# A change to a kernel

A Trainium2 kernel in Tile. Each change is traced through the code before it is run; then its result is given, and at the end why.

## The reference

~~~python
import numpy as np
import jax
import jax.numpy as jnp
def _softmax(x, axis=-1):
    return jax.nn.softmax(x, axis=axis)
def _gelu(x):
    return jax.nn.gelu(x, approximate=True)
def _silu(x):
    return jax.nn.silu(x)
def _sigmoid(x):
    return jax.nn.sigmoid(x)
def _layernorm(x, axis=-1, eps=1e-05):
    m = jnp.mean(x, axis=axis, keepdims=True)
    v = jnp.var(x, axis=axis, keepdims=True)
    return (x - m) / jnp.sqrt(v + eps)
def _scatter_add(tgt, idx, src, axis=0):
    return tgt.at[idx].add(src)
def _segment_sum(src, seg, n):
    return jax.ops.segment_sum(src, seg, n)
kernel_name = 'mk_xattn_seq_d1_seqx_r2_f32fa6'
def setup_inputs(seed: int=0):
    np.random.seed(seed)
    _w = jnp.asarray
    def _rec_inputs():
        import jax
        import jax.numpy as jnp
        _rk = jax.random.key(seed)
        x = -0.0001548 + 1 * jax.random.normal(jax.random.fold_in(_rk, 1), (2, 2048, 640), jnp.float32)
        _lenS = 2048 - jax.random.randint(jax.random.fold_in(_rk, 7), (2,), 0, max(1, 2048 // 4) + 1, jnp.int32)
        _lenS2 = 128 - jax.random.randint(jax.random.fold_in(_rk, 8), (2,), 0, max(1, 128 // 4) + 1, jnp.int32)
        _ctx_768P = jax.random.normal(jax.random.fold_in(_rk, 11), (2, 16, 384), jnp.float32)
        _ctx_768c = jax.random.dirichlet(jax.random.fold_in(_rk, 511), 0.3 * jnp.ones((16,), jnp.float32), (2, 128))
        _ctx_768t = jnp.einsum('bsk,bkd->bsd', _ctx_768c, _ctx_768P)
        _ctx_768t = _ctx_768t * jax.lax.rsqrt(jnp.mean(jnp.square(_ctx_768t)) + 1e-12) * 0.953939
        ctx_768 = 0.00141353 + 0.998943 * (_ctx_768t + 0.3 * jax.random.normal(jax.random.fold_in(_rk, 611), (2, 128, 384), jnp.float32))
        return (x, ctx_768)
    x, ctx_768 = _rec_inputs()
    def _L0_xattn_setup():
        import jax, jax.numpy as jnp
        import numpy as np
        HEADS = 8
        NUM_TOKENS = 4
        CROSS_ATTENTION_DIM = 384
        def _mha(q, k, v, heads=HEADS):
            B, Sq, H = q.shape
            Sk = k.shape[1]
            d = H // heads
            qh = q.reshape(B, Sq, heads, d).transpose(0, 2, 1, 3)
            kh = k.reshape(B, Sk, heads, d).transpose(0, 2, 1, 3)
            vh = v.reshape(B, Sk, heads, d).transpose(0, 2, 1, 3)
            scores = jnp.einsum('bhqd,bhkd->bhqk', qh, kh) * jnp.asarray(d, q.dtype) ** (-0.5)
            probs = jax.nn.softmax(scores, axis=-1)
            out = jnp.einsum('bhqk,bhkd->bhqd', probs, vh)
            return out.transpose(0, 2, 1, 3).reshape(B, Sq, H)
        key = jax.random.key(seed)
        ks = jax.random.split(key, 10)
        B, S, H, CAD, T = (4, 512, 640, CROSS_ATTENTION_DIM, NUM_TOKENS)
        sc = 0.02
        return {'hidden_states': jax.random.normal(ks[0], (B, S, H), jnp.float32), 'encoder_hidden_states': jax.random.normal(ks[1], (B, 77 + T, CAD), jnp.float32), 'Wq': jax.random.normal(ks[2], (H, H), jnp.float32) * sc, 'Wk': jax.random.normal(ks[3], (CAD, H), jnp.float32) * sc, 'Wv': jax.random.normal(ks[4], (CAD, H), jnp.float32) * sc, 'Wq_ca': jax.random.normal(ks[5], (T, H), jnp.float32) * sc, 'Wk_ca': jax.random.normal(ks[6], (CAD, H), jnp.float32) * sc, 'Wv_ca': jax.random.normal(ks[7], (CAD, H), jnp.float32) * sc, 'Wout': jax.random.normal(ks[8], (H, H), jnp.float32) * sc, 'b_out': jnp.zeros((H,), jnp.float32)}
    _L0_xattn_all = _L0_xattn_setup()
    _L0_xattn_in = {k: v for k, v in _L0_xattn_all.items() if k in ('Wq', 'Wk', 'Wv', 'Wq_ca', 'Wk_ca', 'Wv_ca', 'Wout', 'b_out')}
    del _L0_xattn_all
    return {'x': x, 'ctx_768': ctx_768, 'L0_xattn_Wq': _L0_xattn_in['Wq'], 'L0_xattn_Wk': _L0_xattn_in['Wk'], 'L0_xattn_Wv': _L0_xattn_in['Wv'], 'L0_xattn_Wq_ca': _L0_xattn_in['Wq_ca'], 'L0_xattn_Wk_ca': _L0_xattn_in['Wk_ca'], 'L0_xattn_Wv_ca': _L0_xattn_in['Wv_ca'], 'L0_xattn_Wout': _L0_xattn_in['Wout'], 'L0_xattn_b_out': _L0_xattn_in['b_out']}
def reference(x, ctx_768, L0_xattn_Wq, L0_xattn_Wk, L0_xattn_Wv, L0_xattn_Wq_ca, L0_xattn_Wk_ca, L0_xattn_Wv_ca, L0_xattn_Wout, L0_xattn_b_out):
    import jax
    import jax.numpy as jnp
    def _L0_xattn_ref(hidden_states, encoder_hidden_states, Wq, Wk, Wv, Wq_ca, Wk_ca, Wv_ca, Wout, b_out):
        import jax, jax.numpy as jnp
        import numpy as np
        HEADS = 8
        NUM_TOKENS = 4
        CROSS_ATTENTION_DIM = 384
        def _mha(q, k, v, heads=HEADS):
            B, Sq, H = q.shape
            Sk = k.shape[1]
            d = H // heads
            qh = q.reshape(B, Sq, heads, d).transpose(0, 2, 1, 3)
            kh = k.reshape(B, Sk, heads, d).transpose(0, 2, 1, 3)
            vh = v.reshape(B, Sk, heads, d).transpose(0, 2, 1, 3)
            scores = jnp.einsum('bhqd,bhkd->bhqk', qh, kh) * jnp.asarray(d, q.dtype) ** (-0.5)
            probs = jax.nn.softmax(scores, axis=-1)
            out = jnp.einsum('bhqk,bhkd->bhqd', probs, vh)
            return out.transpose(0, 2, 1, 3).reshape(B, Sq, H)
        residual = hidden_states
        unet_size = residual.shape[1]
        end_pos = encoder_hidden_states.shape[1] - NUM_TOKENS
        enc = encoder_hidden_states[:, :end_pos, :]
        ca = encoder_hidden_states[:, end_pos:, :]
        query = hidden_states @ Wq
        keyt = enc @ Wk
        valt = enc @ Wv
        hs = _mha(query, keyt, valt)
        ca_q1 = jnp.einsum('btc,th->bch', ca, Wq_ca)
        indices = np.linspace(0, CROSS_ATTENTION_DIM - 1, unet_size).astype(np.int64)
        ca_q1 = ca_q1[:, indices, :]
        ca_hs1 = _mha(ca_q1, residual, residual)
        ca_q2 = ca_hs1 @ Wq
        ca_k2 = ca @ Wk_ca
        ca_v2 = ca @ Wv_ca
        ca_hs2 = _mha(ca_q2, ca_k2, ca_v2)
        out = hs + ca_hs2
        out = out @ Wout + b_out
        out = out + residual
        return out
    x = _L0_xattn_ref(x, ctx_768, L0_xattn_Wq, L0_xattn_Wk, L0_xattn_Wv, L0_xattn_Wq_ca, L0_xattn_Wk_ca, L0_xattn_Wv_ca, L0_xattn_Wout, L0_xattn_b_out)
    return x
_drawn_inputs = setup_inputs
def setup_inputs(seed=0):
    import zlib
    import numpy as np
    out = dict(_drawn_inputs(seed))
    spreads = {'L0_xattn_b_out': (0.0, 0.1)}
    factors = {'L0_xattn_Wq': 7.813, 'L0_xattn_Wk': 7.767, 'L0_xattn_Wq_ca': 8.0, 'L0_xattn_Wk_ca': 8.0}
    for name, (base, spread) in spreads.items():
        noise = np.random.default_rng([zlib.crc32(name.encode()), seed]).standard_normal(out[name].shape)
        drawn = base * np.exp(spread * noise) if base else spread * noise
        out[name] = jnp.asarray(drawn.astype(out[name].dtype))
    for name, factor in factors.items():
        out[name] = (out[name] * factor).astype(out[name].dtype)
    return out
~~~

## The kernel

This version passes the check below. Parts that the changes do not touch are left out, as marked.

~~~python
from contextlib import ExitStack
import concourse.bass as bass
import concourse.tile as tile
from concourse import mybir
from concourse.masks import make_identity
from concourse._compat import with_exitstack
F32 = mybir.dt.float32
AF = mybir.ActivationFunctionType
ALU = mybir.AluOpType
AX = mybir.AxisListType
P = 128
HEADS = 8
T = 4
WITHIN = "within"
class TensorInOrder:
    def __init__(self, tc):
        self.tc, self.us = tc, 0.0
    def matmul(self, out, lhsT, rhs, **kw):
        ins = self.tc.nc.tensor.matmul(out, lhsT, rhs, **kw)
        self.tc.keep_in_program_order(ins)
        n = 1
        for size in rhs.shape[1:]:
            n *= size
        if min(lhsT.shape[0], lhsT.shape[1]) <= 32:
            self.us += (n / 1.2 + 97) / 2e3
        elif min(lhsT.shape[0], lhsT.shape[1]) <= 64:
            self.us += (n / 1.2 + 54) / 1e3
        else:
            self.us += 2 * max(n / 1.2, 109) / 1e3
    def transpose(self, out, in_, ident):
        ins = self.tc.nc.tensor.transpose(out, in_, ident)
        self.tc.keep_in_program_order(ins)
        self.us += 0.109
class Fill:
    def __init__(self, done, *parts):
        self.done, self.parts, self.open, self.us = done, list(parts), False, 0.0
    def add(self, *parts):
        self.parts += parts
    def blocked(self):
        return not self.parts or any(
            not w() if callable(w) else w not in self.done
            for w in getattr(self.parts[0], "needs", ())
        )
    def step(self, pe):
        if self.blocked():
            return False
        before = pe.us
        at = next(self.parts[0], self)
        self.us += pe.us - before
        self.open = at is WITHIN
        if at is self:
            self.parts.pop(0)
        return True
class Stage:
    def __init__(self, done, what, gen, *needs):
        self.done, self.what, self.gen, self.needs = done, what, gen, needs
    def __iter__(self):
        return self
    def __next__(self):
        self.needs = ()
        try:
            return next(self.gen)
        except StopIteration:
            self.done.add(self.what)
            raise
class Slots:
    def __init__(self, done, pool, number):
        self.done, self.pool = done, pool
        self.users = [set() for _ in range(number)]
    def free(self, n):
        return lambda: sum(u <= self.done for u in self.users) >= n
    def tile(self, shape, name, users):
        at = next(i for i, u in enumerate(self.users) if u <= self.done)
        self.users[at] = set(users)
        return self.pool.tile(shape, F32, tag=f"slot{at}", name=name)
class Mix:
    def __init__(self, pe, *fills):
        self.pe, self.fills, self.at = pe, [[f, w, f.us] for f, w in fills], None
    def step(self):
        if self.at is not None and self.at.open:
            return self.at.step(self.pe)
        for f, w, us in sorted(self.fills, key=lambda x: (x[0].us - x[2]) / x[1]):
            if f.step(self.pe):
                self.at = f
                return True
        return False
    def run(self, us=None):
        while us is None or us > 0:
            before = self.pe.us
            if not self.step():
                return 0.0
            if us is not None:
                us -= self.pe.us - before
        return us
    def until(self, done, what):
        while what not in done:
            for f, _, _ in self.fills:
                if any(getattr(p, "what", None) == what for p in f.parts):
                    while self.at is not None and self.at is not f and self.at.open:
                        self.at.step(self.pe)
                    self.at = f
                    if not f.step(self.pe):
                        assert what in done or self.step(), what
                    break
            else:
                assert what in done, what
@with_exitstack
def kernel_body(
# ... lines 109 to 121 left out
):
    nc = tc.nc
    pe = TensorInOrder(tc)
    B, S, H = x.shape
    NTOK, CAD = enc.shape[1], enc.shape[2]
    NK = NTOK - T
    D = H // HEADS
    NCH = H // P
    NCC = CAD // P
    NST = S // P
    NSB = S // 512
    HALF = H // 2
    SCALE = float(D) ** -0.5
    NUM, DEN = CAD - 1, S - 1
    T1 = T - 1
    Y = HEADS * T1
    D2 = 2 * D
    R = D2 - P
    G = 32
    ONE = Y + T
    const = ctx.enter_context(tc.tile_pool(name="const", bufs=1))
    xrow = ctx.enter_context(tc.tile_pool(name="xrow", bufs=3))
    xqp = ctx.enter_context(tc.tile_pool(name="xqp", bufs=1))
    hbm = ctx.enter_context(tc.tile_pool(name="hbm", bufs=2, space=bass.MemoryType.DRAM))
    done = set()
    slots = Slots(done, xqp, NSB + 1)
    ps_m = ctx.enter_context(tc.tile_pool(name="ps_m", bufs=3, space=bass.MemoryType.PSUM))
    ps_a = ctx.enter_context(tc.tile_pool(name="ps_a", bufs=1, space=bass.MemoryType.PSUM))
    matmul = pe.matmul
    transpose = pe.transpose
    ps_turns = [ps_m]
    ps_turn = [0]
    def mm_tile(name, pool=None):
        if pool is None:
            pool = ps_turns[ps_turn[0] % len(ps_turns)]
            ps_turn[0] += 1
        return pool.tile([P, 512], F32, tag="mm", name=name)
    on = ["A"]
    turn = [0]
    def evacuate(dst, src):
        turn[0] += 1
        if on[0][turn[0] % len(on[0])] == "A":
            nc.scalar.copy(dst, src)
        else:
            nc.vector.tensor_copy(dst, src)
    ident = const.tile([P, P], F32, name="ident")
    make_identity(nc, ident)
    def band(t, pattern, width, base=0):
        nc.gpsimd.memset(t, 1.0)
        nc.gpsimd.affine_select(
            out=t, in_=t, compare_op=ALU.is_ge, fill=0.0,
            base=base, pattern=pattern, channel_multiplier=1,
        )
        nc.gpsimd.affine_select(
            out=t, in_=t, compare_op=ALU.is_ge, fill=0.0,
            base=width - 1 - base, pattern=[[-a, n] for a, n in pattern], channel_multiplier=-1,
        )
    side = const.tile([P, 2], F32, name="side")
    band(side, [[-D, 2]], D)
    quarter = const.tile([P, 4], F32, name="quarter")
    band(quarter, [[-R, 4]], R)
    halves = const.tile([P, 2], F32, name="halves")
    nc.gpsimd.tensor_tensor(halves, quarter[:, :2], quarter[:, 2:], ALU.add)
    ones4 = const.tile([P, 4], F32, name="ones4")
    band(ones4, [[-G, 4]], 1, -ONE)
    ones = const.tile([P, 1], F32, name="ones")
    nc.vector.tensor_reduce(ones, ones4, AX.X, ALU.add)
    VH = 2 * R
    VR = D - VH
    side2 = const.tile([P, 2], F32, name="side2")
    band(side2, [[-VH, 2]], VH)
    eighth = const.tile([P, HEADS], F32, name="eighth")
    band(eighth, [[-VR, HEADS]], VR)
    s2f = const.tile([P, NCC, HEADS, T], F32, name="s2f")
    nc.gpsimd.memset(s2f, 0.0)
    wq_sb = const.tile([P, NCH, H], F32, name="wq_sb")
    wq4 = const.tile([P, NCH, P], F32, name="wq4")
    wout_sb = const.tile([P, NCH, H], F32, name="wout_sb")
    bias_sb = const.tile([P, H], F32, name="bias_sb")
    wyz = const.tile([P, B, 4, 2, G], F32, name="wyz")
    wyz4 = const.tile([P, B, 4, G], F32, name="wyz4")
    nc.gpsimd.memset(wyz, 0.0)
    nc.gpsimd.memset(wyz4, 0.0)
    kpad = const.tile([P, B, 3 * 4, NK], F32, name="kpad")
    vpad = [const.tile([P, HEADS, VH + 2 * VR], F32, name=f"vpad_{b}") for b in range(B)]
    y_sb = const.tile([P, NST, HEADS, G], F32, name="y_sb")
    w2_sb = const.tile([B * HEADS * T, H], F32, name="w2_sb")
    p2pad = const.tile([P, NCC, B, HEADS, T], F32, name="p2pad")
    cap = ctx.enter_context(tc.tile_pool(name="cap", bufs=1))
    small = ctx.enter_context(tc.tile_pool(name="small", bufs=3))
    sp_stack = ExitStack()
    sp = sp_stack.enter_context(tc.tile_pool(name="setup", bufs=1))
    STEPS = P * NUM // DEN + 1
    steps = sp.tile([P, NST, STEPS], F32, name="steps")
    nc.gpsimd.memset(steps, 1.0)
    first = sp.tile([P, NST], F32, name="first")
    for st in range(NST):
        q0 = st * P * NUM // DEN
        nc.vector.memset(first[:, st : st + 1], float(q0))
        nc.gpsimd.affine_select(
            out=steps[:, st], in_=steps[:, st], compare_op=ALU.is_ge, fill=0.0,
            base=NUM * P * st - DEN * (q0 + 1), pattern=[[-DEN, STEPS]], channel_multiplier=NUM,
        )
    counted = sp.tile([P, NST], F32, name="counted")
    nc.vector.tensor_reduce(counted, steps, AX.X, ALU.add)
    nc.vector.tensor_tensor(counted, counted, first, ALU.add)
    query = const.tile([P, NST], mybir.dt.uint32, name="query")
    nc.vector.tensor_copy(query, counted)
    ctx_sb = sp.tile([NTOK, B, CAD], F32, name="ctx_sb")
    nc.sync.dma_start(ctx_sb, enc.rearrange("b t c -> t b c"))
    wqca_sb = sp.tile([T, H], F32, name="wqca_sb")
    nc.sync.dma_start(wqca_sb, Wq_ca)
    def by_chunk(t):
        g = t.rearrange("p (c d) -> p c d", c=4)
        return g[:, :, :P], g[:, :, P:]
    def load_x(b, st, name):
        t = xrow.tile([P, H], F32, tag="x", name=f"{name}_{b}_{st}")
        nc.sync.dma_start(t, x[b, st * P : (st + 1) * P, :])
        return t
    def block_rows(name):
        return xrow.tile([P, 4 * H], F32, tag="xz", name=name, bufs=1)
    ca0 = const.tile([P, 2, CAD], F32, name="ca0")
    def load_ca(b):
        nc.gpsimd.memset(ca0, 0.0)
        for g in range(4):
            for u in range(2):
                row = G * g + Y
                nc.gpsimd.dma_start(ca0[row : row + T, u, :], enc[b, NK:, :])
    load_ca(0)
    def load_grouped(dst, w):
        nc.sync.dma_start(dst[:, :4, :], w.rearrange("(c r) n -> r c n", c=4)[:P])
        for g in range(4):
            nc.sync.dma_start(dst[R * g : R * (g + 1), 4, :], w[D2 * g + P : D2 * (g + 1), :])
    w_c = {}
    def load_w(name, w):
        w_c[name] = sp.tile([P, NCC, H], F32, tag="w", name=f"w_{name}", bufs=3)
        nc.sync.dma_start(w_c[name], w.rearrange("(c p) n -> p c n", p=P))
    rows_of = block_rows("xz").rearrange("p (k n) -> p k n", k=4)
    for st in range(4):
# ... lines 261 to 268 left out
    def columns(t, last):
        nc.vector.tensor_copy(
            last.rearrange("p n (g d) -> p n g d", g=4),
            t.rearrange("p n (g d) -> p n g d", g=4)[:, :, :, P:],
        )
        return lambda i, c: t[:, i, D2 * c : D2 * c + P] if c < 4 else last[:, i, :]
    ctxT = sp.tile([P, NCC, B, NTOK], F32, name="ctxT")
    caT = sp.tile([P, NCC, B * T], F32, name="caT")
    wqcaT = sp.tile([P, NCH, T], F32, name="wqcaT")
    def setup_first():
        for cc in range(NCC):
            pt = mm_tile(f"pt_ctx_{cc}")
            for b in range(B):
                transpose(
                    pt[:, b * NTOK : (b + 1) * NTOK], ctx_sb[:, b, cc * P : (cc + 1) * P], ident
                )
            evacuate(ctxT[:, cc, :, :].rearrange("p b t -> p (b t)"), pt[:, : B * NTOK])
        nc.vector.tensor_copy(
            caT.rearrange("p c (b t) -> p c b t", b=B), ctxT[:, :, :, NK:]
        )
        pw = mm_tile("pt_wqca")
        rest = sp.tile([T, P], F32, name="wqca_rest")
        nc.vector.tensor_copy(rest.rearrange("p (g d) -> p g d", g=4), by_chunk(wqca_sb)[1])
        for c in range(NCH):
            src = wqca_sb[:, D2 * c : D2 * c + P] if c < 4 else rest
            transpose(pw[:, c * T : (c + 1) * T], src, ident[:T, :T])
        nc.vector.tensor_copy(wqcaT.rearrange("p c t -> p (c t)"), pw[:, : NCH * T])
        spread_yz(wqcaT.rearrange("p (c x) t -> p c x t", x=1).to_broadcast([P, NCH, B, T]), Y)
    def spread_yz(w, k0):
        k1 = k0 + w.shape[3]
        for b in range(B):
            for j in range(2):
                nc.vector.tensor_scalar(
                    wyz[:, b, :, j, k0:k1], w[:, :4, b, :], side[:, j : j + 1], None, ALU.mult
                )
                nc.vector.tensor_scalar(
                    wyz4[:, b, 2 * j + 1, k0:k1], w[:, 4, b, :], halves[:, j : j + 1], None,
                    ALU.mult,
                )
    wq_of = columns(wq_sb, wq4)
    def setup_a2():
        mask = sp.tile([P, NCH, HEADS], F32, tag="mask", name="mask")
        nc.gpsimd.memset(mask, 0.0)
        for c in range(4):
            nc.gpsimd.tensor_copy(mask[:, c, 2 * c : 2 * c + 2], side)
        nc.gpsimd.tensor_copy(mask[:, 4, :].rearrange("p (g j) -> p g j", j=2)[:, :, 1], quarter)
        kca_of = columns(w_c["kca"], sp.tile([P, NCC, P], F32, tag="w4", name="kca4"))
        p2 = mm_tile("p2_kca")
        for c in range(NCH):
            for cc in range(NCC):
                matmul(
                    p2[:, c * B * T : (c + 1) * B * T],
                    kca_of(cc, c),
                    caT[:, cc, :],
                    start=(cc == 0),
                    stop=(cc == NCC - 1),
                )
        yield 4.0
        load_w("vca", Wv_ca)
        flat = sp.tile([P, NCH, B, T], F32, name="flat_kca")
        nc.vector.tensor_copy(flat.rearrange("p c b t -> p (c b t)"), p2[:, : NCH * B * T])
        diff = sp.tile([P, NCH, B, T1], F32, name="diff_kca")
        nc.vector.tensor_tensor(
            diff, flat[:, :, :, 1:], flat[:, :, :, :1].to_broadcast([P, NCH, B, T1]), ALU.subtract
        )
        blk = sp.tile([P, NCH, B, HEADS, T1], F32, tag="blk", name="blk_kca")
        for b in range(B):
            nc.vector.tensor_tensor(
                blk[:, :, b, :, :],
                diff[:, :, b, :].unsqueeze(2).to_broadcast([P, NCH, HEADS, T1]),
                mask.unsqueeze(3).to_broadcast([P, NCH, HEADS, T1]),
                ALU.mult,
            )
        pa = mm_tile("pa2", ps_a)
        for i in range(NCH):
            wqT = sp.tile([P, NCH, P], F32, tag="wqT", name=f"wqT_{i}", bufs=2)
            for c0, c1 in ((0, 4), (4, NCH)):
                pt = mm_tile(f"pt_wq_{i}_{c0}")
                for c in range(c0, c1):
                    transpose(
                        pt[:, (c - c0) * P : (c - c0 + 1) * P],
                        wq_of(i, c),
                        ident,
                    )
                evacuate(
                    wqT[:, c0:c1, :].rearrange("p c s -> p (c s)"), pt[:, : (c1 - c0) * P]
                )
            yield 1.5
            for c in range(NCH):
                matmul(
                    pa[:, i * B * Y : (i + 1) * B * Y],
                    wqT[:, c, :],
                    blk[:, c, :, :, :].rearrange("p b h t -> p (b h t)"),
                    start=(c == 0),
                    stop=(c == NCH - 1),
                )
            yield 1.5
        spread_yz(pa[:, : NCH * B * Y].rearrange("p (i b k) -> p i b k", i=NCH, b=B), 0)
    def setup_keys():
        load_w("v", Wv)
        k_of = columns(w_c["k"], sp.tile([P, NCC, P], F32, tag="w4", name="k4"))
        for c in range(NCH):
# ... lines 371 to 379 left out
            pk3 = pk[:, : B * NTOK].rearrange("p (b t) -> p b t", b=B)[:, :, :NK]
            for i in range(2 if c < 4 else 4):
                of = side[:, i : i + 1] if c < 4 else quarter[:, i : i + 1]
                nc.vector.tensor_scalar(kpad[:, :, 2 * c + i, :], pk3, of, None, ALU.mult)
            yield
    def setup_values():
# ... lines 386 to 393 left out
        vca = sp.tile([B * T, NCH * P], F32, name="vca")
        def spread(dst, src, u):
            s4 = src.rearrange("p (h d) -> p h d", h=4)
            d4 = dst[:, 4 * u : 4 * u + 4, :]
            evacuate(d4[:, :, :VH], s4[:, :, :VH])
            for j in range(2):
                evacuate(
                    d4.rearrange("p (g j) d -> p g j d", j=2)[
                        :, :, j, VH + VR * j : VH + VR * (j + 1)
                    ],
                    s4.rearrange("p (g j) d -> p g j d", j=2)[:, :, j, VH:],
                )
# ... lines 406 to 431 left out
        vcaT = sp.tile([P, NCH, B, T], F32, name="vcaT")
        evacuate(vcaT.rearrange("p c b t -> p (c b t)"), pt[:, : NCH * B * T])
        mask = sp.tile([P, NCH, HEADS], F32, tag="mask", name="mask_v")
# ... lines 435 to 438 left out
        blk = sp.tile([P, NCH, B, HEADS, T], F32, tag="blk", name="blk_vca")
# ... lines 440 to 453 left out
                        pv[:, :HALF],
                        ctxT[:, cc, b, :],
                        w_c["v"][:, cc, u * HALF : (u + 1) * HALF],
                        start=(cc == 0),
                        stop=(cc == NCC - 1),
                    )
                spread(vpad[b][:NK], pv[:NK, :HALF], u)
                yield
        for u in range(2):
            pw = mm_tile(f"pw2_{u}")
            for c in range(NCH):
                matmul(
                    pw[: B * HEADS * T, :HALF],
                    blk[:, c, :, :, :].rearrange("p b h t -> p (b h t)"),
                    wout_sb[:, c, u * HALF : (u + 1) * HALF],
                    start=(c == 0), stop=(c == NCH - 1),
                )
            evacuate(w2_sb[:, u * HALF : (u + 1) * HALF], pw[: B * HEADS * T, :HALF])
            yield
    late = ExitStack()
    pools = {}
    def open_late():
        for name, bufs in (("ea", 2), ("prod", 1), ("e", 2), ("ht", 5), ("eb", 1), ("pT", 1)):
            pools[name] = late.enter_context(tc.tile_pool(name=f"p_{name}", bufs=bufs))
    xt = {}
    blocks = [(b, sb) for b in range(B) for sb in range(NSB)]
    yz_of, o2_of, q_of, e_of, pT_of, early_of = {}, {}, {}, {}, {}, {}
    def x_tile(b, sb):
        users = [("yz", b, sb)] if (b, sb) not in xt else []
        users += [("q", b, sb)] if b == 0 or not users else []
        xt[b, sb] = slots.tile([P, 4, NCH, P], f"xt_{b}_{sb}", users)
        return xt[b, sb]
    def x_first():
        t = x_tile(0, 0)
        flat = t.rearrange("p k c s -> p (k c s)")
        for n in range(4 * NCH):
            k, c = divmod(n, NCH)
            if n % 4 == 0:
                pt = mm_tile(f"pt_x_{n // 4}")
            transpose(
                pt[:, n % 4 * P : (n % 4 + 1) * P], rows_of[:, k, c * P : (c + 1) * P], ident
            )
            if n % 4 == 3:
                evacuate(flat[:, (n - 3) * P : (n + 1) * P], pt)
    def x_block(b, sb):
        t = x_tile(b, sb)
        xi = block_rows(f"xi_{b}_{sb}")
        most = xi[:, : 4 * 4 * P].rearrange("p (c r a) -> p c r a", c=4, a=R)
        rest = xi[:, 4 * 4 * P :].rearrange("p (r a) -> p r a", a=R)
        v = x[b, 512 * sb : 512 * (sb + 1), :].rearrange("(r s) (c d) -> s c r d", s=R, c=4)
        for i in range(4):
            rows = slice(R * i, R * (i + 1))
            nc.sync.dma_start(most[rows], v[:, :, :, R * i : R * (i + 1)])
            nc.sync.dma_start(rest[rows], v[:, i, :, P:])
        for k in range(4):
            nc.vector.transpose(
                t[:, k, :4], most[:, :, 4 * k : 4 * (k + 1)].rearrange("p c r a -> p c (r a)")
            )
        nc.vector.transpose(t[:, :, 4], rest.rearrange("p (k r) a -> p k (r a)", k=4))
        yield
    def yz_block(b, sb):
        t = xt[b, sb]
        yz = yz_of[b, sb] = cap.tile([P, 2, 512], F32, tag="yz", name=f"yz_{b}_{sb}", bufs=NSB + 1)
        ps = [mm_tile(f"pyz_{b}_{sb}_{u}") for u in range(2)]
        for c in range(4):
            half = slice(2 * G * (c % 2), 2 * G * (c % 2 + 1))
            matmul(
                ps[c // 2][half, :], wyz[:, b, c, :, :].rearrange("p j k -> p (j k)"), t[:, :, c, :],
                start=True, stop=False, skip_group_check=True,
            )
        for u in range(2):
            half = slice(2 * R * u, 2 * R * (u + 1))
            matmul(
                ps[u], wyz4[half, b, :, :].rearrange("p g k -> p (g k)"), t[half, :, 4, :],
                start=False, stop=True, skip_group_check=True,
            )
        for u in range(2):
            nc.scalar.activation(yz[:, u, :], ps[u], AF.Identity, bias=ones)
        yield
        for u in range(2):
            py = mm_tile(f"pt_y_{b}_{sb}_{u}")
            for k in range(4):
                transpose(py[:, k * P : (k + 1) * P], yz[:, u, k * P : (k + 1) * P], ident)
            evacuate(
                y_sb[:, 4 * sb : 4 * sb + 4, 4 * u : 4 * u + 4, :].rearrange("p s g k -> p s (g k)"),
                py.rearrange("p (s k) -> p s k", s=4),
            )
            yield
    def maxima(b, sq, mx, sb, gap):
        yz = yz_of[b, sb]
        for ct in range(NCC):
            for u in range(2):
                q4 = sq.tile([P, 4, 512], F32, tag="sq", name=f"s1_{b}_{sb}_{ct}_{u}")
                for g in range(4):
                    matmul(
                        q4[:, g, :],
                        ca0[G * g : G * (g + 1), u, ct * P : (ct + 1) * P],
                        yz[G * g : G * (g + 1), u, :],
                        start=True,
                        stop=True,
                    )
                nc.vector.tensor_reduce(mx[:, ct, u, :, sb], q4, AX.X, ALU.max)
                yield gap
                if (ct, u) == (1, 0):
                    done.add(("half", b, sb))
    def less_maxima(b, mx):
        mt = pools["ea"].tile([P, NCC, 2, P], F32, tag="ea", name=f"mt_{b}")
        nc.gpsimd.memset(mt, 0.0)
        mt_cols = mt.rearrange("p a j (g k) -> p (a j) g k", k=32)[:, :, :, ONE]
        nc.vector.tensor_reduce(mt_cols, mx.rearrange("p a j g s -> p (a j) g s"), AX.X, ALU.max)
        yield 1.0
        for j in range(2):
            pm = mm_tile(f"pm_{b}_{j}")
            for ct in range(NCC):
                transpose(pm[:, ct * P : (ct + 1) * P], mt[:, ct, j, :], ident)
            nc.vector.tensor_tensor(ca0[:, j, :], ca0[:, j, :], pm[:, :CAD], ALU.subtract)
        yield 1.0
    def contraction(b, sq, gap):
        prod = pools["prod"].tile([P, NCC, 2, 4, Y], F32, tag="prod", name=f"prod_{b}")
        for j in range(2):
            acc = mm_tile(f"acc_{b}_{j}", ps_a)
            def contract(st, e):
                for g in range(4):
                    matmul(
                        acc[32 * g : 32 * (g + 1), :CAD],
                        y_sb[:, st, 4 * j + g, :],
                        e[:, g, :],
                        start=(st == 0),
                        stop=(st == NST - 1),
                    )
            last = None
            for st in range(NST):
                q4 = sq.tile([P, 4, 512], F32, tag="sq", name=f"s2_{b}_{j}_{st}")
                for g in range(4):
                    matmul(
                        q4[:, g, :CAD],
                        yz_of[b, st // 4][G * g : G * (g + 1), j, st % 4 * P : (st % 4 + 1) * P],
                        ca0[G * g : G * (g + 1), j, :],
                        start=True,
                        stop=True,
                    )
                e = pools["ea"].tile([P, 4, CAD], F32, tag="ea", name=f"ea_{b}_{j}_{st}")
                nc.scalar.activation(e, q4[:, :, :CAD], AF.Exp, scale=SCALE)
                if last is not None:
                    contract(st - 1, last)
                last = e
                yield gap
            contract(NST - 1, last)
            accs = pools["ea"].tile([P, 4, CAD], F32, tag="ea", name=f"accs_{b}_{j}")[:, 0, :]
# ... lines 603 to 608 left out
            r = small.tile([P, NCC, 4], F32, tag="r1", name=f"r1_{b}_{j}")
# ... lines 610 to 617 left out
        for ct in range(NCC):
            nc.vector.tensor_reduce(
                s2f[:, ct, :, 1:],
                prod[:, ct, :, :, :].rearrange("p j g (h t) -> p h t (j g)", t=T1),
                AX.X, ALU.add,
            )
        N = NCC * HEADS
        s2 = s2f.rearrange("p a h t -> p (a h) t")
        m2 = small.tile([P, N], F32, tag="m2", name=f"m2_{b}", bufs=1)
        nc.vector.tensor_reduce(m2, s2, AX.X, ALU.max)
        p2 = small.tile([P, N, T], F32, tag="p2", name=f"p2_{b}", bufs=1)
        nc.vector.tensor_tensor(p2, s2, m2.unsqueeze(2).to_broadcast([P, N, T]), ALU.subtract)
        nc.scalar.activation(p2, p2, AF.Exp, scale=SCALE)
        r2 = small.tile([P, N], F32, tag="r2", name=f"r2_{b}", bufs=1)
        nc.vector.tensor_reduce(r2, p2, AX.X, ALU.add)
        nc.vector.reciprocal(r2, r2)
        nc.gpsimd.memset(p2pad, 0.0)
        nc.vector.tensor_tensor(
            p2pad[:, :, b], p2.rearrange("p (a h) t -> p a h t", a=NCC),
            r2.rearrange("p (a h) -> p a h", a=NCC).unsqueeze(3).to_broadcast([P, NCC, HEADS, T]),
            ALU.mult,
        )
        pt = mm_tile(f"pt_p2_{b}")
        yield 3.0
        for ct in range(NCC):
            transpose(
                pt[: B * HEADS * T, ct * P : (ct + 1) * P],
                p2pad[:, ct].rearrange("p b h t -> p (b h t)"), ident,
            )
        p2T = pools["ea"].tile([P, 4, CAD], F32, tag="ea", name=f"p2T_{b}")[: B * HEADS * T, 0, :]
        nc.scalar.copy(p2T, pt[: B * HEADS * T, :CAD])
        yield 1.5
        o2_of[b] = hbm.tile([CAD, H], F32, tag=f"o2_{b}", name=f"o2_{b}", bufs=1)
        for ct in range(NCC):
            o2 = xrow.tile([P, H], F32, tag="x", name=f"o2_{b}_{ct}")
            for u in range(2):
                cols = slice(u * HALF, (u + 1) * HALF)
                po = mm_tile(f"po2_{b}_{ct}_{u}")
                matmul(
                    po[:, :HALF], p2T[:, ct * P : (ct + 1) * P], w2_sb[:, cols],
                    start=True, stop=True,
                )
                nc.vector.tensor_tensor(o2[:, cols], po[:, :HALF], bias_sb[:, cols], ALU.add)
            nc.sync.dma_start(o2_of[b][ct * P : (ct + 1) * P, :], o2)
            yield 1.5
        done.add(("o2", b))
    def queries(n, chunks):
        t = xt[blocks[n]]
        if chunks[0] == 0:
            q_of[n] = slots.tile([P, NCH, 512], f"q_{n}", [("s", 2 * n), ("s", 2 * n + 1)])
        for c in chunks:
            pq = mm_tile(f"pq_{n}_{c}")
            for i in range(NCH):
                matmul(
                    pq, wq_of(i, c), t[:, :, i, :],
                    start=(i == 0), stop=(i == NCH - 1),
                )
                if i < NCH - 1:
                    yield WITHIN
            evacuate(q_of[n][:, c, :], pq)
            yield
    def tiles(m):
        b, m = divmod(m, NST // 2)
        return [(b, 2 * m + k) for k in range(2)]
    def scores(m):
        q = q_of[m // 2]
        for b, st in tiles(m):
            rows = slice(st % 4 * P, (st % 4 + 1) * P)
            e = pools["e"].tile([P, HEADS, NTOK], F32, tag="e", name=f"p_{b}_{st}")
            for u in range(2):
                sc = mm_tile(f"sc_{b}_{st}_{u}")
                for i, c in enumerate((2 * u, 2 * u + 1, 4)):
                    to = sc[:, : 4 * NK].rearrange("p (i j k) -> p i j k", i=2, j=2)
                    n0 = 2 * c if c < 4 else 2 * (4 + u)
                    matmul(
                        to[:, i, :, :] if c < 4 else to[:, :, 1, :],
                        q[:, c, rows],
                        kpad[:, b, n0 : n0 + 2, :],
                        start=(i == 0),
                        stop=(i == 2),
                        skip_group_check=True,
                    )
                s4 = sc[:, : 4 * NK].rearrange("p (h k) -> p h k", k=NK)
                m = small.tile([P, 4], F32, tag="m", name=f"m_{b}_{st}_{u}")
                nc.vector.tensor_reduce(m, s4, AX.X, ALU.max)
                nc.vector.tensor_tensor(
                    e[:, 4 * u : 4 * u + 4, :NK], s4,
                    m.unsqueeze(2).to_broadcast([P, 4, NK]), ALU.subtract,
                )
                if u == 0:
                    yield
            et = e[:, :, :NK]
            nc.scalar.activation(et, et, AF.Exp, scale=SCALE)
            nc.gpsimd.memset(e[:, :, NK:], 0.0)
            r = small.tile([P, HEADS], F32, tag="r", name=f"r_{b}_{st}")
            nc.vector.tensor_reduce(r, et, AX.X, ALU.add)
            nc.vector.reciprocal(r, r)
            nc.gpsimd.tensor_tensor(et, et, r.unsqueeze(2).to_broadcast([P, HEADS, NK]), ALU.mult)
            e_of[b, st] = e
            yield
    def turned(m):
        eb = pools["eb"].tile([P, 4, 2, HEADS, R], F32, tag="eb", name=f"eb_{m}")
        for k, at in enumerate(tiles(m)):
            nc.vector.transpose(eb[:, :, k], e_of.pop(at).rearrange("p h (j b) -> p j h b", j=4))
        kept = hbm.tile([P, 4, 2 * HEADS * R], F32, tag="hbm", name=f"kept_{m}")
        nc.sync.dma_start(kept, eb.rearrange("p j k h a -> p j (k h a)"))
        pT = pT_of[m] = pools["pT"].tile([P, 4, 2, HEADS, R], F32, tag="pT", name=f"pT_{m}")
        by_keys = kept.rearrange("(i b) j n -> j b i n", i=4)
        for j in range(4):
            nc.sync.dma_start(
                pT[R * j : R * (j + 1)].rearrange("p i k h a -> p i (k h a)"), by_keys[j]
            )
        yield
    def values(m):
        N = 2 * P
        b = tiles(m)[0][0]
        xr = [load_x(b, tiles(m)[0][1], "xo")]
        pT = pT_of.pop(m)
        hsT = []
        for c0, n in ((0, 2), (2, 2), (4, 1)):
            ph = mm_tile(f"ph_{m}_{c0}")
            for k in range(n):
                for h in (2 * (c0 + k), 2 * (c0 + k) + 1) if c0 < 4 else ():
                    half = slice(VH * (h % 2), VH * (h % 2 + 1))
                    matmul(
                        ph[half, k * N : (k + 1) * N], vpad[b][:, h, :VH], pT[:, :, :, h, :].rearrange("p i k a -> p k i a"),
                        start=True, stop=True, skip_group_check=True,
                    )
            for h in (0, 2, 4, 6, 1, 3, 5, 7) if c0 == 4 else ():
                quarter = slice(R * (h // 2), R * (h // 2 + 1))
                matmul(
                    ph[quarter, :N], vpad[b][:, h, VH:], pT[:, :, :, h, :].rearrange("p i k a -> p k i a"),
                    start=(h % 2 == 0), stop=(h % 2 == 1), skip_group_check=True,
                )
            t = pools["ht"].tile([P, n * N], F32, tag=f"ht{n}", name=f"hsT_{m}_{c0}", bufs=2)
            evacuate(t, ph[:, : n * N])
            hsT += [t[:, k * N : (k + 1) * N] for k in range(n)]
            yield
        for k, (b, st) in enumerate(tiles(m)):
            rows = slice(k * P, (k + 1) * P)
            if k == 0:
                xr.append(load_x(b, st + 1, "xo"))
            whole = ("o2", b) in done
            if whole:
                add_second(xr[k], b, st)
            for u in range(2):
                cols = slice(u * HALF, (u + 1) * HALF)
                po = mm_tile(f"po_{b}_{st}_{u}")
                for c in range(NCH):
                    matmul(
                        po[:, :HALF], hsT[c][:, rows], wout_sb[:, c, cols],
                        start=(c == 0), stop=(c == NCH - 1),
                    )
                    if c == 2:
                        yield WITHIN
                nc.vector.tensor_tensor(xr[k][:, cols], xr[k][:, cols], po[:, :HALF], ALU.add)
                yield
            if whole:
                nc.sync.dma_start(out[b, st * P : (st + 1) * P, :], xr[k])
            else:
                early_of[b, st] = hbm.tile([P, H], F32, tag="early", name=f"early_{b}_{st}", bufs=8)
                nc.sync.dma_start(early_of[b, st], xr[k])
    def add_second(t, b, st):
        nc.gpsimd.indirect_dma_start(
            out=t, out_offset=None, in_=o2_of[b],
            in_offset=bass.IndirectOffsetOnAxis(ap=query[:, st : st + 1], axis=0),
            compute_op=ALU.add,
        )
    def completed(b, st):
        t = xrow.tile([P, H], F32, tag="x", name=f"xe_{b}_{st}")
        nc.sync.dma_start(t, early_of.pop((b, st)))
        add_second(t, b, st)
        nc.sync.dma_start(out[b, st * P : (st + 1) * P, :], t)
        yield
    def stage(what, gen, *needs):
        return Stage(done, what, gen, *needs)
    def pair(first, second):
        live = [first, second]
        while live:
            for g in list(live):
                at = WITHIN
                while at is WITHIN:
                    at = next(g, live)
                    if at is live:
                        live.remove(g)
                    else:
                        yield at
    def chain(*parts):
        for p in parts:
            yield from p
    def weave(main, fill):
        due = 0.0
        for gap in main:
            due = fill.run(due + gap)
    mx_of = {}
    sq_stack = ExitStack()
    sq = sq_stack.enter_context(tc.tile_pool(name="ps_sq", bufs=1, space=bass.MemoryType.PSUM))
    units = B * NST // 2
    def begin(b):
        mx_of[b] = small.tile([P, NCC, 2, 4, NSB], F32, tag="mx", name=f"mx_{b}", bufs=1)
    def ahead(m):
        parts, needs = [], []
        if m + 1 < units:
            parts.append(turned(m + 1))
        if m + 2 < units:
            parts.append(stage(("s", m + 2), scores(m + 2)))
        n = m // 2 + 2
        if NSB <= n < len(blocks):
            if m % 2 == 0:
                parts.append(queries(n, (0, 1, 2)))
                needs += [("again", *blocks[n]), slots.free(1)]
            else:
                parts.append(stage(("q", *blocks[n]), queries(n, (3, 4))))
        return stage(("t", m), pair(chain(*parts), values(m)), *needs)
    setup_first()
    begin(0)
    x_first()
    def adapter_stages(kind, b, sb, *needs):
        gen = x_block(b, sb) if kind == "x" else yz_block(b, sb)
        return stage((kind, b, sb), gen, *needs)
    def early(n):
        needs = [("x", *blocks[n])] if n else []
        return stage(("q", *blocks[n]), queries(n, range(NCH)), slots.free(1), *needs)
    own = Fill(
        done,
        adapter_stages("x", 0, 1),
        stage("keys", setup_keys()),
        adapter_stages("yz", 0, 1, ("half", 0, 0)),
        adapter_stages("x", 0, 2),
        stage("values", setup_values()),
        adapter_stages("yz", 0, 2, ("half", 0, 1)),
        adapter_stages("x", 0, 3),
        adapter_stages("yz", 0, 3, ("half", 0, 2)),
    )
    text = Fill(done, early(0), early(1), early(2))
    Mix(pe, (text, 1)).run(5.0)
    fill = Mix(pe, (own, 1), (text, 1))
    weave(setup_a2(), fill)
    own.parts.insert(0, adapter_stages("yz", 0, 0))
    for sb in range(NSB):
        fill.until(done, ("yz", 0, sb))
        weave(maxima(0, sq, mx_of[0], sb, 3.0), fill)
    fill.until(done, "values")
    sp_stack.close()
    open_late()
    text.add(
        early(3), stage(("s", 0), scores(0)), stage("turned", turned(0)),
        stage(("s", 1), scores(1)), *[ahead(m) for m in range(units)],
    )
    weave(less_maxima(0, mx_of[0]), fill)
    ps_turns[:] = [ps_m]
    on[0] = "D"
    own.add(adapter_stages("x", 1, 0, slots.free(1), ("q", *blocks[NSB - 1])))
    weave(contraction(0, sq, 2.0), fill)
    begin(1)
    on[0] = "A"
    ps_turns[:] = [ps_m, ps_m, ps_m, ps_a]
    own.add(adapter_stages("yz", 1, 0), *[stage("early", completed(*at)) for at in early_of])
    for sb in range(1, NSB):
        own.add(
            adapter_stages("x", 1, sb, slots.free(1)),
            adapter_stages("yz", 1, sb, ("half", 1, sb - 1)),
        )
    own.add(*[stage(("again", 1, sb), x_block(1, sb), slots.free(2)) for sb in range(NSB)])
    fill = Mix(pe, (own, 1), (text, 1))
    for sb in range(NSB):
        fill.until(done, ("yz", 1, sb))
        weave(maxima(1, sq, mx_of[1], sb, 4.8), fill)
    weave(less_maxima(1, mx_of[1]), fill)
    ps_turns[:] = [ps_m]
    on[0] = "AD"
    weave(contraction(1, sq, 2.0), fill)
    own.add(*[stage("early", completed(*at)) for at in early_of])
    sq_stack.close()
    ps_rest = ctx.enter_context(tc.tile_pool(name="ps_r", bufs=4, space=bass.MemoryType.PSUM))
    ps_turns[:] = [ps_m, ps_m, ps_m, ps_a, ps_rest, ps_rest, ps_rest, ps_rest]
    fill.run()
    assert not own.parts and not text.parts
    late.close()
_INS = [
    "x", "ctx_768", "L0_xattn_Wq", "L0_xattn_Wk", "L0_xattn_Wv", "L0_xattn_Wq_ca",
    "L0_xattn_Wk_ca", "L0_xattn_Wv_ca", "L0_xattn_Wout", "L0_xattn_b_out",
]
_OUTS = [((2, 2048, 640), "float32")]
def kernel(**inputs):
    import numpy as _np
    import concourse.bacc as _bacc
    import concourse.tile as _tile
    from concourse import mybir as _mybir
    from concourse.bass_utils import run_bass_kernel_spmd as _run
    nc = _bacc.Bacc("TRN2", target_bir_lowering=False, num_devices=1)
    arrays, args = {}, []
    for name in _INS:
        a = _np.ascontiguousarray(inputs[name])
        arrays[f"in_{name}_dram"] = a
        args.append(nc.dram_tensor(f"in_{name}_dram", a.shape, _mybir.dt.from_np(a.dtype), kind="ExternalInput").ap())
    for i, (shape, dtype) in enumerate(_OUTS):
        dt = _mybir.dt.from_np(_np.dtype(dtype))
        args.append(nc.dram_tensor(f"out_{i}_dram", shape, dt, kind="ExternalOutput").ap())
    with _tile.TileContext(nc) as tc:
        kernel_body(tc, *args)
    r = _run(nc, [arrays], core_ids=[0])
    got = tuple(r.results[0][f"out_{i}_dram"] for i in range(len(_OUTS)))
    return got[0]
~~~

## The check

Each version is built for the chip and then run in the instruction-level simulator with its race detector on. The run must end, and the outputs must be finite and agree with the reference within bounds. A version can fail by a data race, a semaphore race, a deadlock, NaN or inf, wrong values, a read of memory that it has not written, or a refusal by the build. The simulator fills memory that was never written with NaN and refuses most reads of bytes that still belong to an earlier tile. Tile gives a tile its slot at its first write; tiles of one tag take their slots in the order in which the code first writes them, while other ready work may be reordered; a deadlock over slots is found when the kernel is built.

## Change 1, to the kernel above

~~~diff
--- before.py
+++ after.py
@@ -478,13 +478,15 @@
     xt = {}
     blocks = [(b, sb) for b in range(B) for sb in range(NSB)]
     yz_of, o2_of, q_of, e_of, pT_of, early_of = {}, {}, {}, {}, {}, {}
-    def x_tile(b, sb):
-        users = [("yz", b, sb)] if (b, sb) not in xt else []
-        users += [("q", b, sb)] if b == 0 or not users else []
-        xt[b, sb] = slots.tile([P, 4, NCH, P], f"xt_{b}_{sb}", users)
-        return xt[b, sb]
+    def x_tile(b, sb, again):
+        users = [] if again else [("yz", b, sb)]
+        users += [("q", b, sb)] if again or b == 0 else []
+        t = slots.tile([P, 4, NCH, P], f"xt_{b}_{sb}", users)
+        for kind in ("q",) if again else ("q", "yz") if b == 0 else ("yz",):
+            xt[kind, b, sb] = t
+        return t
     def x_first():
-        t = x_tile(0, 0)
+        t = x_tile(0, 0, False)
         flat = t.rearrange("p k c s -> p (k c s)")
         for n in range(4 * NCH):
             k, c = divmod(n, NCH)
@@ -495,8 +497,8 @@
             )
             if n % 4 == 3:
                 evacuate(flat[:, (n - 3) * P : (n + 1) * P], pt)
-    def x_block(b, sb):
-        t = x_tile(b, sb)
+    def x_block(b, sb, again=False):
+        t = x_tile(b, sb, again)
         xi = block_rows(f"xi_{b}_{sb}")
         most = xi[:, : 4 * 4 * P].rearrange("p (c r a) -> p c r a", c=4, a=R)
         rest = xi[:, 4 * 4 * P :].rearrange("p (r a) -> p r a", a=R)
@@ -512,7 +514,7 @@
         nc.vector.transpose(t[:, :, 4], rest.rearrange("p (k r) a -> p k (r a)", k=4))
         yield
     def yz_block(b, sb):
-        t = xt[b, sb]
+        t = xt["yz", b, sb]
         yz = yz_of[b, sb] = cap.tile([P, 2, 512], F32, tag="yz", name=f"yz_{b}_{sb}", bufs=NSB + 1)
         ps = [mm_tile(f"pyz_{b}_{sb}_{u}") for u in range(2)]
         for c in range(4):
@@ -661,10 +663,13 @@
             nc.sync.dma_start(o2_of[b][ct * P : (ct + 1) * P, :], o2)
             yield 1.5
         done.add(("o2", b))
+    def room(n):
+        q_of[n] = slots.tile([P, NCH, 512], f"q_{n}", [("s", 2 * n), ("s", 2 * n + 1)])
+        yield from ()
     def queries(n, chunks):
-        t = xt[blocks[n]]
-        if chunks[0] == 0:
-            q_of[n] = slots.tile([P, NCH, 512], f"q_{n}", [("s", 2 * n), ("s", 2 * n + 1)])
+        t = xt["q", *blocks[n]]
+        if n not in q_of:
+            yield from room(n)
         for c in chunks:
             pq = mm_tile(f"pq_{n}_{c}")
             for i in range(NCH):
@@ -772,7 +777,9 @@
                         yield WITHIN
                 nc.vector.tensor_tensor(xr[k][:, cols], xr[k][:, cols], po[:, :HALF], ALU.add)
                 yield
-            if whole:
+            if ("o2", b) in done:
+                if not whole:
+                    add_second(xr[k], b, st)
                 nc.sync.dma_start(out[b, st * P : (st + 1) * P, :], xr[k])
             else:
                 early_of[b, st] = hbm.tile([P, H], F32, tag="early", name=f"early_{b}_{st}", bufs=8)
@@ -824,6 +831,7 @@
         n = m // 2 + 2
         if NSB <= n < len(blocks):
             if m % 2 == 0:
+                parts.insert(0, room(n))
                 parts.append(queries(n, (0, 1, 2)))
                 needs += [("again", *blocks[n]), slots.free(1)]
             else:
@@ -849,7 +857,7 @@
         adapter_stages("x", 0, 3),
         adapter_stages("yz", 0, 3, ("half", 0, 2)),
     )
-    text = Fill(done, early(0), early(1), early(2))
+    text = Fill(done, *[early(n) for n in range(NSB)])
     Mix(pe, (text, 1)).run(5.0)
     fill = Mix(pe, (own, 1), (text, 1))
     weave(setup_a2(), fill)
@@ -861,8 +869,8 @@
     sp_stack.close()
     open_late()
     text.add(
-        early(3), stage(("s", 0), scores(0)), stage("turned", turned(0)),
-        stage(("s", 1), scores(1)), *[ahead(m) for m in range(units)],
+        stage(("s", 0), scores(0)), stage("turned", turned(0)), stage(("s", 1), scores(1)),
+        *[ahead(m) for m in range(units)],
     )
     weave(less_maxima(0, mx_of[0]), fill)
     ps_turns[:] = [ps_m]
@@ -878,8 +886,8 @@
             adapter_stages("x", 1, sb, slots.free(1)),
             adapter_stages("yz", 1, sb, ("half", 1, sb - 1)),
         )
-    own.add(*[stage(("again", 1, sb), x_block(1, sb), slots.free(2)) for sb in range(NSB)])
-    fill = Mix(pe, (own, 1), (text, 1))
+    again = Fill(done, *[stage(("again", 1, sb), x_block(1, sb, True), slots.free(2)) for sb in range(NSB)])
+    fill = Mix(pe, (own, 1), (text, 1), (again, 1))
     for sb in range(NSB):
         fill.until(done, ("yz", 1, sb))
         weave(maxima(1, sq, mx_of[1], sb, 4.8), fill)
@@ -892,7 +900,7 @@
     ps_rest = ctx.enter_context(tc.tile_pool(name="ps_r", bufs=4, space=bass.MemoryType.PSUM))
     ps_turns[:] = [ps_m, ps_m, ps_m, ps_a, ps_rest, ps_rest, ps_rest, ps_rest]
     fill.run()
-    assert not own.parts and not text.parts
+    assert not own.parts and not text.parts and not again.parts
     late.close()
 _INS = [
     "x", "ctx_768", "L0_xattn_Wq", "L0_xattn_Wk", "L0_xattn_Wv", "L0_xattn_Wq_ca",
~~~

### Trace

1. Hunks in order.
- `x_tile`: takes `again`; `xt` is keyed ("q"|"yz", b, sb); users and tags slot0..slot4 are unchanged.
- `x_first`, `x_block`, `yz_block`: pass the flag or read the new key.
- `room(n)` claims the slot of q_n; `queries` calls it only if n is missing.
- `values`: tests `("o2", b) in done` again before storing; may call `add_second` late.
- `ahead`: `room(n)` heads the chain for even m.
- `early(3)` moves into the first `text`.
- The second pass over x gets its own Fill, `again`, a third member of the last Mix; the assert covers it.

2. Keys: is every name written before its read? With b=0, `x_tile` writes both "q" and "yz". With b=1 the first pass writes "yz" and the second writes "q". `yz_block(1,sb)` follows the x stage in `own`. `queries(4..7)` sits behind `("again", *blocks[n])`, and that stage is named done only after `x_block` returns. An early `again` no longer replaces the tile that `yz_block` reads, so the two passes may overlap.

3. `room`: its body claims the slot and then runs `yield from ()`, yielding nothing. The first `next` on the ahead stage therefore claims q_n at once, in the same step in which `slots.free(1)` was tested. `queries(n,(3,4))` finds n in `q_of`; `early(n)` does not, and claims under its own `slots.free(1)`.

4. First trips with 5 slots. `adapter_stages("x", 0, 2)` and `("x", 0, 3)` have no slot test, so can `next(i for ...)` run dry? At x02, q1 exists only if early(0) ended, and yz00 precedes, so x00 is then free: at most q0, x01, q1 are held. At x03, q2 implies early(1) ended, and yz01 is done: q0, q1, q2, x02 make four and x03 takes the fifth. early(3) needs x03 done, so it always comes after this claim. It waits for `slots.free(1)`, met when early(2) and yz02 end. The move cannot starve these claims.

5. Middle trips: can `again` starve `own` or `text`? `slots.free(2)` leaves one slot free after each claim. Before `room(n)` at even m, q_(n-2) has been released (scores up to m+1 are done), so only q_(n-1) is held among queries. With at most three agains, that is four. `own` holds at most one x, since x(1,sb+1) follows yz(1,sb).
The full case is q3, q4, a0, a1, a2 with x waiting. ahead(4) has begun and ahead(5) has no needs, so text runs on. At its end q3 and a0 are freed and `until` tries `own` first. If x holds the last slot, yz(1,sb) needs only the half mark of the previous maxima, already set when the main line waits for it. The assert in `until` therefore has a runnable step.

6. Last trips: at `fill.run()` no x remains. q_(n-1) and at most three agains leave one slot for q_n; if a later again is missing, the earlier ones have been consumed and two slots are free. All three lists empty.

7. `values`, late branch. `whole` is read before ten matmuls with yields between, so o2 can finish inside. Then xr[k] already holds x plus the product, and `add_second` accumulates o2 rows before the store. The row is counted once: either `whole` added it, or this branch does, or `completed` does. Such a unit makes no `early_of` entry after the list was collected. The operand forms equal those in `completed`: GpSimd, SBUF destination, DRAM source, unique destination rows. Tile orders the three accesses to xr[k].

8. Does that lengthen xr's life into a slot cycle? Tag "x" has 3 buffers. xr0 and xr1 may be live while o2_0, o2_1, o2_2 are written, and the late add makes xr wait for all three. o2_0 takes the third buffer; its release depends on its DMA into `o2_of`, not on xr. Slots come from a free pool, so o2_1 can take that buffer next. Only one unit's `values` is open at a time, so two xr is the most. No cycle follows.

9. "early" is declared with `bufs=8` in the DRAM pool `hbm`; its tiles before o2 are counted here. For b=0, ahead(4) waits for `again`, absent from the Mix until contraction(0) ends, so at most units 0..3, eight tiles.
For b=1, text now advances during maxima(1). By `pe.us`, a unit costs about 19 us, and about 30 with queries. Contraction(0) gives about 75 us, so text stands near unit 3.4. Maxima(1) gives 24*4.8 = 115 us, minus about 11 for yz; less_maxima and contraction(1) add about 75. Reaching unit 8 takes about 130 of those 180, leaving about two units, four tiles.
If x waits in `until` push text to the end of ahead(7) before maxima(1,3), about 104 us remain: 31.8+27.5+31.8 is three units and part of a fourth, seven tiles or so. That is no more than the eight of b=0.

10. Are early entries queued twice? The first list stands before x(1,1) in `own`, so `completed` pops all before yz(1,1); the second list holds only b=1 entries.

11. PSUM: `ps_turns[:] = [ps_m]` before contraction(1), whose `acc` is in ps_a with one buffer. If a pq of ps_a were left open with three or four matmuls to go, the first 2.0 us gap would run only two or three of them, and `acc` would precede the rest in PE's kept order: a cycle. This needs pq, in ps_a (one turn in four), just opened at that boundary. The moved schedule decides it and printed costs do not settle the exact step; the odds are a few per cent. At contraction(0) `ps_turns` was only ps_m, so it cannot happen there.

12. Reuse of slot tags: a claim occurs only when all users are done in code order, so readers are traced earlier and Tile's release wait covers them. The one-buffer xz tag is filled and read inside one step of `x_block`. contraction, setup_keys and setup_values are partly left out, and nothing here rests on them.

13. Weighing: no certain fault was found. The residual risk is the open pq at contraction(1), a deadlock of the build. The riskiest new access is the late `add_second` on xr[k], closed by the re-test `if ("o2", b) in done` with `if not whole`. The version is expected to pass.

Verdict before the run: it passes the check (chance of passing: 84 in 100).

### Result

The version passed the check. It also gave the right result on a Trainium2 chip.

## Why change 1 passed

A near version produced NaN or inf:

~~~text
output 0 (2, 2048, 640): relative error nan (under 2e-2 is asked for); farthest at (1, 256, 0): nan for 0.14409330487251282; 81920 of 2621440 elements are not finite
~~~

From that version to this one (the hunks that bear on the fault; 7 others are left out):

~~~diff
--- before.py
+++ after.py
@@ -776,5 +778,7 @@
                 nc.vector.tensor_tensor(xr[k][:, cols], xr[k][:, cols], po[:, :HALF], ALU.add)
                 yield
-            if whole:
+            if ("o2", b) in done:
+                if not whole:
+                    add_second(xr[k], b, st)
                 nc.sync.dma_start(out[b, st * P : (st + 1) * P, :], xr[k])
             else:
@@ -890,25 +887,19 @@
             adapter_stages("yz", 1, sb, ("half", 1, sb - 1)),
         )
-    again = Fill(done, *[stage(("again", 1, sb), x_block(1, sb), slots.free(2)) for sb in range(NSB)])
+    again = Fill(done, *[stage(("again", 1, sb), x_block(1, sb, True), slots.free(2)) for sb in range(NSB)])
     fill = Mix(pe, (own, 1), (text, 1), (again, 1))
     for sb in range(NSB):
         fill.until(done, ("yz", 1, sb))
-        print(round(pe.us,1), 'weave(maxima(1, sq, mx_of[1], sb, 4.8), fill)', [len(f[0].parts) for f in fill.fills] if 'fill' in dir() and hasattr(fill,'fills') else '', max([d[1] for d in done if d[0]=='t' and isinstance(d[1],int)] or [-1]))
         weave(maxima(1, sq, mx_of[1], sb, 4.8), fill)
-    print(round(pe.us,1), 'weave(less_maxima(1, mx_of[1]), fill)', [len(f[0].parts) for f in fill.fills] if 'fill' in dir() and hasattr(fill,'fills') else '', max([d[1] for d in done if d[0]=='t' and isinstance(d[1],int)] or [-1]))
     weave(less_maxima(1, mx_of[1]), fill)
     ps_turns[:] = [ps_m]
     on[0] = "AD"
-    print(round(pe.us,1), 'weave(contraction(1, sq, 2.0), fill)', [len(f[0].parts) for f in fill.fills] if 'fill' in dir() and hasattr(fill,'fills') else '', max([d[1] for d in done if d[0]=='t' and isinstance(d[1],int)] or [-1]))
     weave(contraction(1, sq, 2.0), fill)
     own.add(*[stage("early", completed(*at)) for at in early_of])
-    print(round(pe.us,1), 'sq_stack.close()', [len(f[0].parts) for f in fill.fills] if 'fill' in dir() and hasattr(fill,'fills') else '', max([d[1] for d in done if d[0]=='t' and isinstance(d[1],int)] or [-1]))
     sq_stack.close()
     ps_rest = ctx.enter_context(tc.tile_pool(name="ps_r", bufs=4, space=bass.MemoryType.PSUM))
     ps_turns[:] = [ps_m, ps_m, ps_m, ps_a, ps_rest, ps_rest, ps_rest, ps_rest]
-    print(round(pe.us,1), 'fill.run()', [len(f[0].parts) for f in fill.fills] if 'fill' in dir() and hasattr(fill,'fills') else '', max([d[1] for d in done if d[0]=='t' and isinstance(d[1],int)] or [-1]))
     fill.run()
     assert not own.parts and not text.parts and not again.parts
-    print(round(pe.us,1), 'late.close()', [len(f[0].parts) for f in fill.fills] if 'fill' in dir() and hasattr(fill,'fills') else '', max([d[1] for d in done if d[0]=='t' and isinstance(d[1],int)] or [-1]))
     late.close()
 _INS = [
~~~

The risky place is the store at the end of `values`. `whole` is read before a tile's ten output matmuls, and these yield. `contraction` ends with `done.add(("o2", b))`; right after `weave(contraction(1, sq, 2.0), fill)` the list `own.add(*[stage("early", completed(*at)) for at in early_of])` is taken once.

In the near version a tile that read `whole` as false and finished after that point still took the `else` of `if whole:`. It went to an `early` buffer in DRAM and entered `early_of` when no later line reads it, so its rows of `out` were never stored.

The message fits: 81920 / 640 = 128 rows, one tile, and (1, 256, 0) is the first row of `st` = 2. That is k = 0 of unit 9, likely the unit suspended when the contraction ended. The simulator fills unwritten memory with NaN.

`if ("o2", b) in done:` with `if not whole: add_second(xr[k], b, st)` tests again at the store, so such a tile gets its o2 rows once and goes to `out`. The rule comes from the code; the message names no pair.

The earlier passing kernel had the same `if whole:`. Its `again` stages queued in `own` behind `yz(1, 3)` and held `ahead(4)` back, so likely no batch-1 unit was open then.

The trace in hindsight. Step 7 decided it, and by the real cause: "makes no early_of entry after the list was collected". It did not say that the lost tile would leave output rows unwritten.

False: step 7, "the three accesses to xr[k]". In the late branch there are five: the load, two `tensor_tensor` adds, the indirect add and the store. The conclusion is unchanged.

Step 9's estimate, about two units past unit 8, agrees with the near version's lost tile in unit 9. The pass settles that step 11's open `ps_a` tile at `contraction(1)` was not met as a deadlock in this schedule; steps 9 and 11 were estimates from `pe.us`. Step 11 is also false for a `pq` with three matmuls to go: at 0.853 us each the first 2.0 us gap runs three, so only one with four to go would be left open. Step 9 counts 73 us of printed gaps in `contraction`, parts of which are left out, so step 12's "nothing here rests on them" does not hold for that estimate.

To carry over. When a change to the schedule lets a generator be suspended across the point where a list of pending work is collected, check that a flag read before its yields is tested again at the store, or the item joins a list nobody reads.
